# A change to a kernel

A Trainium2 kernel in Tile for eight cores. Each change is traced through the code before it is run; then its result is given, and at the end why.

## The inputs

From the reference program:

~~~python
kernel_name = 'mk_adaln_d1_jaxref_r8_867e32'
_drawn_inputs = setup_float32
def setup_float32(seed: int=0):
    np.random.seed(seed)
    _w = jnp.asarray
    def _L0_attn_setup():
        import jax, jax.numpy as jnp
        import numpy as np
        import math
        D_MODEL = 128
        NUM_HEADS = 16
        D_K = D_MODEL // NUM_HEADS
        B, S = (2, 256)
        def _linear_weight(key, out_f, in_f):
            return jax.random.normal(key, (out_f, in_f), jnp.float32) * math.sqrt(2.0 / in_f)
        key = jax.random.key(0)
        ks = jax.random.split(key, 5)
        x = jax.random.normal(ks[0], (B, S, D_MODEL), jnp.float32)
        return {'x': x, 'Wq': _linear_weight(ks[1], D_MODEL, D_MODEL), 'bq': jnp.zeros((D_MODEL,), jnp.float32), 'Wk': _linear_weight(ks[2], D_MODEL, D_MODEL), 'bk': jnp.zeros((D_MODEL,), jnp.float32), 'Wv': _linear_weight(ks[3], D_MODEL, D_MODEL), 'bv': jnp.zeros((D_MODEL,), jnp.float32), 'Wo': _linear_weight(ks[4], D_MODEL, D_MODEL), 'bo': jnp.zeros((D_MODEL,), jnp.float32)}
    _L0_attn_in = _L0_attn_setup()
    def _L0_ffn_setup():
        import jax, jax.numpy as jnp
        import numpy as np
        B, T, E = (2, 256, 128)
        NEXP, TOPK, INTER = (8, 2, 176)
        key = jax.random.key(0)
        ks = jax.random.split(key, 5)
        s = 0.02
        return {'x': jax.random.normal(ks[0], (B, T, E), dtype=jnp.float32), 'gate_w': jax.random.normal(ks[1], (NEXP, E), dtype=jnp.float32) * s, 'wg': jax.random.normal(ks[2], (NEXP, INTER, E), dtype=jnp.float32) * s, 'wu': jax.random.normal(ks[3], (NEXP, INTER, E), dtype=jnp.float32) * s, 'wd': jax.random.normal(ks[4], (NEXP, E, INTER), dtype=jnp.float32) * s}
    _L0_ffn_in = _L0_ffn_setup()
    _L0_c = _w((lambda *s: np.random.randn(*s).astype(np.float32) * 0.05)(16, 128))
    _L0_wmod = _w((lambda *s: np.random.randn(*s).astype(np.float32) * 0.05)(128, 6 * 128) * 128 ** (-0.5))
    _d = {'L0_attn_x': _L0_attn_in['x'], 'L0_attn_Wq': _L0_attn_in['Wq'], 'L0_attn_bq': _L0_attn_in['bq'], 'L0_attn_Wk': _L0_attn_in['Wk'], 'L0_attn_bk': _L0_attn_in['bk'], 'L0_attn_Wv': _L0_attn_in['Wv'], 'L0_attn_bv': _L0_attn_in['bv'], 'L0_attn_Wo': _L0_attn_in['Wo'], 'L0_attn_bo': _L0_attn_in['bo'], 'L0_ffn_gate_w': _L0_ffn_in['gate_w'], 'L0_ffn_wg': _L0_ffn_in['wg'], 'L0_ffn_wu': _L0_ffn_in['wu'], 'L0_ffn_wd': _L0_ffn_in['wd'], 'L0_c': _L0_c, 'L0_wmod': _L0_wmod}
    _x0 = _d['L0_attn_x']
    _d['L0_attn_x'] = jax.random.normal(jax.random.fold_in(jax.random.key(0), 1), (16, 512, 128), dtype=_x0.dtype)
    del _x0
    return _d
def setup_float32(seed=0):
    import zlib
    import numpy as np
    out = dict(_drawn_inputs(seed))
    spreads = {'L0_attn_bq': (0.0, 0.687),
     'L0_attn_bk': (0.0, 0.8),
     'L0_attn_bv': (0.0, 0.1),
     'L0_attn_bo': (0.0, 0.327)}
    factors = {'L0_ffn_gate_w': 8.0, 'L0_ffn_wg': 8.0, 'L0_ffn_wu': 8.0, 'L0_ffn_wd': 8.0}
    for name, (base, spread) in spreads.items():
        noise = np.random.default_rng([zlib.crc32(name.encode()), seed]).standard_normal(out[name].shape)
        drawn = base * np.exp(spread * noise) if base else spread * noise
        out[name] = jnp.asarray(drawn.astype(out[name].dtype))
    for name, factor in factors.items():
        out[name] = (out[name] * factor).astype(out[name].dtype)
    return out
def setup_inputs():
    return {k: jnp.asarray(v).astype(jnp.bfloat16) for k, v in setup_float32(0).items()}
~~~

## The kernel

This version passes the check below.

~~~python
import concourse.tile as tile
import concourse.bass as bass
from concourse import mybir
from concourse.masks import make_identity
BF = mybir.dt.bfloat16
F32 = mybir.dt.float32
ACTF = mybir.ActivationFunctionType
ALU = mybir.AluOpType
D = 128
NH = 16
DK = 8
NE = 8
INTER = 176
NI = NE * INTER
NCH = NI // 128
EPS = 1e-5
SCALE = 8.0 ** -0.5
NDV = 6
CORES = ("core_a", "core_b", "hbm")
def input_shard_spec():
    return {
        "L0_attn_x": (CORES, None, None),
        "L0_c": (CORES, None),
    }
def kernel(tc, ins, outs):
    nc = tc.nc
    out = outs[0]
    x, c = ins["L0_attn_x"], ins["L0_c"]
    groups = [list(range(8))]
    with (
        tc.sbuf_pool(name="const", bufs=1) as cp,
        tc.sbuf_pool(name="work", bufs=2) as wp,
        tc.sbuf_pool(name="ffn", bufs=3) as fp,
        tc.sbuf_pool(name="probs", bufs=4) as pp,
        tc.psum_pool(name="ps_s", bufs=4) as ps_s,
        tc.psum_pool(name="ps_pv", bufs=1) as ps_pv,
        tc.psum_pool(name="ps_m", bufs=3) as ps_m,
        tc.manual_schedule(),
    ):
        x_sb = cp.tile([128, 2, 4, D], BF, name="x_sb")
        xv = x[:, :, :].rearrange("b (p j) d -> p b j d", p=128)
        cT = cp.tile([128, 2], BF, name="cT")
        wq_sb = cp.tile([128, D], BF, name="wq_sb")
        wk_sb = cp.tile([128, D], BF, name="wk_sb")
        wv_sb = cp.tile([128, D], BF, name="wv_sb")
        wo_sb = cp.tile([128, D], BF, name="wo_sb")
        wmod_sb = cp.tile([128, 6 * D], BF, name="wmod_sb")
        bqk = cp.tile([128, 2], BF, name="bqk")
        bvT = cp.tile([128, 1], BF, name="bvT")
        boT = cp.tile([128, 1], BF, name="boT")
        wg_sb = cp.tile([128, NCH, D], BF, name="wg_sb")
        wu_sb = cp.tile([128, NCH, D], BF, name="wu_sb")
        wd_sb = cp.tile([128, NE, INTER], BF, name="wd_sb")
        gw_sb = cp.tile([NE, D], BF, name="gw_sb")
        nc.sync.dma_start(out=x_sb[:, 0], in_=xv[:, 0])
        nc.scalar.dma_start(out=cT[:], in_=c[:, :].rearrange("b d -> d b"))
        nc.scalar.dma_start(out=wmod_sb[:], in_=ins["L0_wmod"][:, :])
        nc.sync.dma_start(out=wk_sb[:], in_=ins["L0_attn_Wk"][:, :])
        nc.sync.dma_start(out=wq_sb[:], in_=ins["L0_attn_Wq"][:, :])
        nc.sync.dma_start(out=wv_sb[:], in_=ins["L0_attn_Wv"][:, :])
        nc.sync.dma_start(out=bqk[:, 1:2], in_=ins["L0_attn_bk"][:].unsqueeze(1))
        nc.sync.dma_start(out=bqk[:, 0:1], in_=ins["L0_attn_bq"][:].unsqueeze(1))
        nc.sync.dma_start(out=bvT[:], in_=ins["L0_attn_bv"][:].unsqueeze(1))
        nc.sync.dma_start(out=x_sb[:, 1], in_=xv[:, 1])
        nc.sync.dma_start(out=wg_sb[:], in_=ins["L0_ffn_wg"][:, :, :].flatten_outer_dims().rearrange("(p k) d -> p k d", p=128))
        nc.sync.dma_start(out=wu_sb[:], in_=ins["L0_ffn_wu"][:, :, :].flatten_outer_dims().rearrange("(p k) d -> p k d", p=128))
        nc.sync.dma_start(out=wo_sb[:], in_=ins["L0_attn_Wo"][:, :])
        nc.sync.dma_start(out=boT[:], in_=ins["L0_attn_bo"][:].unsqueeze(1))
        nc.sync.dma_start(out=wd_sb[:], in_=ins["L0_ffn_wd"][:, :, :].rearrange("e o i -> o e i"))
        nc.sync.dma_start(out=gw_sb[:], in_=ins["L0_ffn_gate_w"][:, :])
        def psm(shape=(128, 512), dt=F32):
            return ps_m.tile(list(shape), dt, name="m", tag="m")
        wz = cp.tile([128, 512], BF, name="wz")
        nc.vector.memset(wz[:], 0.0)
        tl = cp.tile([128, 1], F32, name="tl")
        nc.scalar.activation(tl[:], wz[:, 0:1], ACTF.Tanh)
        nhalf = cp.tile([128, 8], F32, name="nhalf")
        nc.vector.memset(nhalf[:], -0.5)
        id_f = cp.tile([128, 128], F32, name="id_f")
        make_identity(nc, id_f[:])
        id_b = cp.tile([128, 128], BF, name="id_b")
        nc.gpsimd.tensor_copy(id_b[:], id_f[:])
        hmask = cp.tile([128, NH], F32, name="hmask")
        nc.vector.tensor_reduce(hmask[:], id_f[:].rearrange("p (h d) -> p h d", h=NH), mybir.AxisListType.X, ALU.add)
        Vaug = cp.tile([128, 2, 4, NH, DK + 1], BF, name="Vaug")
        KM = [cp.tile([128, NH, 512], BF, name=f"KM{b}") for b in range(2)]
        QT = cp.tile([128, 2, 512], BF, name="QT")
        KT = cp.tile([128, 2, 512], BF, name="KT")
        warm_ps = ps_pv.tile([128, 512], F32, name="pv", tag="pv")
        def warm(n):
            for _ in range(n):
                nc.tensor.matmul(warm_ps[:], lhsT=wz[:, 0:128], rhs=wz[:], start=True, stop=True, skip_group_check=True)
        warm(6)
        def ln_stats(src4, n, name):
            st = wp.tile([128, n, 6], F32, name=name + "_st")
            mv = wp.tile([128, n, 2], F32, name=name + "_mv")
            rs = wp.tile([128, n], F32, name=name + "_rs")
            for j0 in range(0, n, 2):
                j1 = min(j0 + 2, n)
                for j in range(j0, j1):
                    nc.vector.bn_stats(out=st[:, j], in_=src4[:, j])
                for j in range(j0, j1):
                    nc.vector.bn_aggr(out=mv[:, j], in_=st[:, j])
                nc.vector.tensor_scalar_add(rs[:, j0:j1], mv[:, j0:j1, 1], EPS)
                nc.gpsimd.tensor_tensor(rs[:, j0:j1], rs[:, j0:j1], nhalf[:, j0:j1], ALU.pow)
            return mv, rs
        def ln_apply(src4, n, mv, rs, name, eng):
            z = wp.tile([128, n, D], F32, name=name + "_z")
            for j in range(n):
                eng.tensor_scalar(z[:, j], src4[:, j], mv[:, j, 0:1], rs[:, j:j + 1], ALU.subtract, ALU.mult)
            return z
        mvrs0 = ln_stats(x_sb[:, 0], 4, "ln1")
        c_t = cp.tile([128, 2], F32, name="c_t")
        nc.scalar.activation(c_t[:], cT[:], ACTF.Tanh, scale=0.5)
        wmod_f = cp.tile([128, 6 * D], F32, name="wmod_f")
        nc.scalar.copy(wmod_f[:, 0:256], wmod_sb[:, 0:256])
        silT = cp.tile([128, 2], F32, name="silT")
        nc.vector.scalar_tensor_tensor(silT[:], c_t[:], 1.0, cT[:], ALU.add, ALU.mult)
        nc.vector.tensor_scalar_mul(silT[:], silT[:], 0.5)
        nc.gpsimd.tensor_copy(wmod_f[:, 256:], wmod_sb[:, 256:])
        nc.gpsimd.memset(KM[0][:, NDV:].bitcast(F32), 0.0)
        nc.gpsimd.memset(Vaug[:, :, :, :, DK:DK + 1], 1.0)
        modT = cp.tile([128, 4, 2], F32, name="modT")
        def mod_mm(js):
            ps = psm()
            for k, j in enumerate(js):
                nc.tensor.matmul(ps[:, 2 * k:2 * k + 2], lhsT=wmod_f[:, j * D:(j + 1) * D], rhs=silT[:], start=True, stop=True, skip_group_check=True)
            return ps
        wqkvT = cp.tile([128, 3, D], BF, name="wqkvT")
        ps = psm([128, 3, 128], BF)
        for i, w in ((1, wk_sb), (0, wq_sb), (2, wv_sb)):
            nc.tensor.transpose(ps[:, i], w[:], id_b[:])
        nc.scalar.copy(wqkvT[:], ps[:])
        pm = mod_mm((0, 1))
        warm(1)
        mv0, rs0 = mvrs0
        z0 = wp.tile([128, 4, D], F32, name="ln1_z")
        nb0 = cp.tile([128, 4], F32, name="nb0")
        for j0 in (0, 2):
            nc.vector.scalar_tensor_tensor(nb0[:, j0:j0 + 2], mv0[:, j0:j0 + 2, 0], -1.0, rs0[:, j0:j0 + 2], ALU.mult, ALU.mult)
            nc.vector.tensor_scalar(z0[:, j0], x_sb[:, 0, j0], mv0[:, j0, 0:1], rs0[:, j0:j0 + 1], ALU.subtract, ALU.mult)
            nc.scalar.activation(z0[:, j0 + 1], x_sb[:, 0, j0 + 1], ACTF.Identity, bias=nb0[:, j0 + 1:j0 + 2], scale=rs0[:, j0 + 1:j0 + 2])
        nc.vector.tensor_copy(modT[:, 0], pm[:, 0:2])
        nc.vector.tensor_scalar_add(modT[:, 1], pm[:, 2:4], 1.0)
        def zT_of(z, n):
            ps = psm()
            for j in range(n):
                nc.tensor.transpose(ps[:, j * 128:(j + 1) * 128], z[:, j], id_f[:])
            return ps
        def km(h, c0=0, c1=512):
            nc.vector.tensor_scalar_mul(KM[0][:, h, c0:c1], KT[:, 0, c0:c1], hmask[:, h:h + 1])
        def km_dma(b, h):
            nc.sync.dma_start(out=KM[b][DK * h:DK * h + DK, h], in_=KT[DK * h:DK * h + DK, b])
        def v_proj(b, hT):
            ps = psm()
            for j in range(4):
                nc.tensor.matmul(ps[:, j * 128:(j + 1) * 128], lhsT=hT[:, j * 128:(j + 1) * 128], rhs=wqkvT[:, 2], start=True, stop=True, skip_group_check=True)
            (nc.scalar.copy if b == 0 else nc.vector.tensor_copy)(
                Vaug[:, b, :, :, 0:DK], ps[:].rearrange("p (j h d) -> p j h d", j=4, h=NH))
        def bank():
            return ps_s.tile([128, 512], F32, name="S", tag="S")
        zb = [bank(), bank()]
        for j in range(4):
            nc.tensor.transpose(zb[j // 2][:, (j % 2) * 128:(j % 2) * 128 + 128], z0[:, j], id_f[:])
        hT0 = wp.tile([128, 512], BF, name="hT")
        nc.scalar.activation(hT0[:, 0:256], zb[0][:, 0:256], ACTF.Identity, bias=modT[:, 0, 0:1], scale=modT[:, 1, 0:1])
        nc.vector.tensor_scalar(hT0[:, 256:512], zb[1][:, 0:256], modT[:, 1, 0:1], modT[:, 0, 0:1], ALU.mult, ALU.add)
        pm2 = mod_mm((3, 4, 2, 5))
        kb = [bank(), psm()]
        qb = [bank(), psm()]
        for c in range(2):
            nc.tensor.matmul(kb[c][:, 0:256], lhsT=wqkvT[:, 1], rhs=hT0[:, c * 256:c * 256 + 256], start=True, stop=True, skip_group_check=True)
            nc.tensor.matmul(qb[c][:, 0:256], lhsT=wqkvT[:, 0], rhs=hT0[:, c * 256:c * 256 + 256], start=True, stop=True, skip_group_check=True)
        nc.scalar.activation(KT[:, 0, 0:256], kb[0][:, 0:256], ACTF.Identity, bias=bqk[:, 1:2])
        nc.vector.tensor_scalar_add(QT[:, 0, 0:256], qb[0][:, 0:256], bqk[:, 0:1])
        nc.scalar.activation(KT[:, 0, 256:512], kb[1][:, 0:256], ACTF.Identity, bias=bqk[:, 1:2])
        km(0, 0, 256)
        km(0, 256, 512)
        v_proj(0, hT0)
        for h in range(1, NDV):
            km(h)
        for h in range(NDV, NH):
            km_dma(0, h)
        nc.vector.tensor_scalar_add(QT[:, 0, 256:512], qb[1][:, 0:256], bqk[:, 0:1])
        for c in range(4):
            nc.gpsimd.memset(KM[1][:, 4 * c:4 * c + 4].bitcast(F32), 0.0)
        def place(chunk, u):
            n_kt = 4 // chunk[2]
            per = 4 // n_kt
            return u // per, n_kt * (u % per), n_kt, chunk[2] * 128
        def qk(chunk, u):
            b, j0, nj = chunk
            h, k0, n_kt, W = place(chunk, u)
            S = bank()
            for ki in range(n_kt):
                nc.tensor.matmul(
                    S[:, ki * W:(ki + 1) * W], lhsT=KM[b][:, h, (k0 + ki) * 128:(k0 + ki + 1) * 128],
                    rhs=QT[:, b, j0 * 128:j0 * 128 + W], start=True, stop=True, skip_group_check=True)
            return S
        def exp(S):
            P = pp.tile([128, 512], BF, name="P", tag="P")
            nc.scalar.activation(P[:], S[:], ACTF.Exp, scale=SCALE)
            return P
        def pvmm(chunk, u, P, pv):
            b, j0, nj = chunk
            h, k0, n_kt, W = place(chunk, u)
            for ki in range(n_kt):
                for j in range(nj):
                    nc.tensor.matmul(pv[:, j, h], lhsT=P[:, ki * W + j * 128:ki * W + (j + 1) * 128], rhs=Vaug[:, b, k0 + ki, h],
                                     start=(u == 0 and ki == 0 and j == 0), stop=(k0 + ki == 3), skip_group_check=True)
        def normalise(chunk, pv):
            nj = chunk[2]
            rec = wp.tile([128, nj, NH], F32, name="rec", tag="rec")
            nc.vector.reciprocal(rec[:], pv[:, :, :, DK])
            O = wp.tile([128, nj, D], BF, name="O", tag="O")
            nc.vector.tensor_tensor(O[:].rearrange("p j (h d) -> p j h d", h=NH), pv[:, :, :, 0:DK],
                                    rec[:].unsqueeze(3).to_broadcast([128, nj, NH, DK]), ALU.mult)
            return O
        def qkv1():
            mv, rs = ln_stats(x_sb[:, 1], 4, "ln1")
            yield 2
            z = ln_apply(x_sb[:, 1], 4, mv, rs, "ln1", nc.vector)
            yield 1.5
            ps = psm()
            for j in range(4):
                nc.tensor.transpose(ps[:, j * 128:(j + 1) * 128], z[:, j], id_f[:])
            hT = wp.tile([128, 512], BF, name="hT")
            nc.vector.tensor_scalar(hT[:], ps[:], modT[:, 1, 1:2], modT[:, 0, 1:2], ALU.mult, ALU.add)
            yield 1.5
            for i, dst in ((1, KT), (0, QT)):
                ps = psm()
                nc.tensor.matmul(ps[:], lhsT=wqkvT[:, i], rhs=hT[:], start=True, stop=True)
                nc.vector.tensor_scalar_add(dst[:, 1], ps[:], bqk[:, i:i + 1])
                if i == 1:
                    for h in range(NH):
                        km_dma(1, h)
                yield 1
            v_proj(1, hT)
            yield 1
        W_ = {}
        def weights():
            nc.vector.tensor_copy(modT[:, 2], pm2[:, 0:2])
            nc.vector.tensor_scalar_add(modT[:, 3], pm2[:, 2:4], 1.0)
            graw = cp.tile([128, 4], F32, name="graw")
            nc.vector.tensor_copy(graw[:], pm2[:, 4:8])
            gabs = cp.tile([128, 4], F32, name="gabs")
            nc.vector.scalar_tensor_tensor(gabs[:], graw[:], -1.0, graw[:], ALU.mult, ALU.max)
            nc.vector.tensor_scalar_max(gabs[:], gabs[:], 0.25)
            gsg = cp.tile([128, 4], F32, name="gsg")
            nc.vector.tensor_scalar(gsg[:], graw[:], 0.0, 2.0, ALU.is_ge, ALU.mult)
            gcl = cp.tile([128, 4], F32, name="gcl")
            nc.vector.scalar_tensor_tensor(gcl[:], gsg[:], -1.0, gabs[:], ALU.add, ALU.mult)
            yield 1
            W_["wgT"] = cp.tile([128, NCH, 128], BF, name="wgT")
            W_["wuT"] = cp.tile([128, NCH, 128], BF, name="wuT")
            for nm, src in (("wgT", wg_sb), ("wuT", wu_sb)):
                for k0 in range(0, NCH, 4):
                    n = min(4, NCH - k0)
                    ps = psm([128, 4, 128], BF)
                    for k in range(n):
                        nc.tensor.transpose(ps[:, k], src[:, k0 + k], id_b[:])
                    nc.vector.tensor_copy(W_[nm][:, k0:k0 + n], ps[:, 0:n])
                    yield 0.8
            wos = cp.tile([128, 2, 128], BF, name="wos")
            for b in range(2):
                nc.vector.tensor_scalar_mul(wos[:, b], wo_sb[:], gcl[:, b:b + 1])
            yield 1
            W_["woT"] = woT = cp.tile([128, 2, 128], BF, name="woT")
            ps = psm([128, 2, 128], BF)
            for b in range(2):
                nc.tensor.transpose(ps[:, b], wos[:, b], id_b[:])
            nc.vector.tensor_copy(woT[:], ps[:])
            W_["xr"] = xr = cp.tile([128, 2, 4, D], F32, name="xr")
            yield 1
            ps = psm()
            for b in range(2):
                nc.tensor.matmul(ps[:, b:b + 1], lhsT=woT[:, b], rhs=bvT[:], start=True, stop=True, skip_group_check=True)
            gbo = cp.tile([128, 2], F32, name="gbo")
            nc.vector.scalar_tensor_tensor(gbo[:], gcl[:, 0:2], boT[:, 0:1], ps[:, 0:2], ALU.mult, ALU.add)
            gbx = cp.tile([128, 2, 128], F32, name="gbx")
            for b in range(2):
                nc.gpsimd.tensor_copy(gbx[:, b], gbo[:, b:b + 1].to_broadcast([128, 128]))
            yield 1.5
            ps = psm([128, 2, 128])
            for b in range(2):
                nc.tensor.transpose(ps[:, b], gbx[:, b], id_f[:])
            gbr = cp.tile([128, 2, 128], F32, name="gbr")
            nc.vector.tensor_copy(gbr[:], ps[:])
            for b in range(2):
                nc.gpsimd.tensor_tensor(xr[:, b], x_sb[:, b], gbr[:, b:b + 1].to_broadcast([128, 4, D]), ALU.add)
            yield 1
            ps = psm([128, 8], BF)
            nc.tensor.transpose(ps[:], gw_sb[:], id_b[0:8, 0:8])
            W_["gwT"] = cp.tile([128, NE], F32, name="gwT")
            nc.vector.tensor_copy(W_["gwT"][:], ps[:])
            W_["wdT"] = cp.tile([128, 2, NCH, 128], BF, name="wdT")
            W_["gcl"] = gcl
            yield from down_weights(0)
        def down_weights(b):
            wds = cp.tile([128, NI], BF, name=f"wds{b}")
            nc.vector.tensor_scalar_mul(wds[:], wd_sb[:].rearrange("p e i -> p (e i)"), W_["gcl"][:, 2 + b:3 + b])
            wdv = wds[:].rearrange("p (q k) -> p k q", k=NCH)
            yield 1.2
            for k0 in range(0, NCH, 4):
                n = min(4, NCH - k0)
                ps = psm([128, 4, 128], BF)
                for k in range(n):
                    nc.tensor.transpose(ps[:, k], wdv[:, k0 + k], id_b[:])
                nc.vector.tensor_copy(W_["wdT"][:, b, k0:k0 + n], ps[:, 0:n])
                yield 0.8
        ov = out[:, :, :].rearrange("(r b) (p j) d -> b p r j d", b=2, j=4)
        def gather(b, j0, nj, yout):
            every = cp.tile([128, 8, nj * D], BF, name=f"every{b}{j0}")
            with tc.collective(replica_groups=groups, shared_outs=[every[:]], sems=1) as cc:
                (recv,) = cc.sems
                inc = cc.remote_dma_broadcast_einops(every[:], yout[:].rearrange("p j d -> p (j d)"), remote_sem=recv, repeat="R p f -> S p R f")
                cc.wait_inc(recv, inc, acquire=[every[:]])
            nc.sync.dma_start(out=ov[b][:, :, j0:j0 + nj], in_=every[:].rearrange("p r (j d) -> p r j d", j=nj))
        def ffn(chunk, O, last):
            b, j0, nj = chunk
            T = nj * 128
            ps = psm([128, T], BF)
            for j in range(nj):
                nc.tensor.transpose(ps[:, j * 128:(j + 1) * 128], O[:, j], id_b[:])
            OT = wp.tile([128, T], BF, name="OT", tag="OT")
            nc.vector.tensor_copy(OT[:], ps[:])
            yield 1
            x2 = wp.tile([128, nj, D], F32, name="x2", tag="x2")
            ps = psm()
            for j in range(nj):
                nc.tensor.matmul(ps[:, j * 128:(j + 1) * 128], lhsT=OT[:, j * 128:(j + 1) * 128], rhs=W_["woT"][:, b], start=True, stop=True, skip_group_check=True)
            nc.vector.tensor_tensor(x2[:], ps[:, 0:T].rearrange("p (j d) -> p j d", j=nj), W_["xr"][:, b, j0:j0 + nj], ALU.add)
            mv, rs = ln_stats(x2, nj, "ln2")
            yield 2
            z = ln_apply(x2, nj, mv, rs, "ln2", nc.vector)
            yield 1
            ps = zT_of(z, nj)
            h2f = wp.tile([128, T], F32, name="h2f", tag="h2f")
            nc.vector.tensor_scalar(h2f[:], ps[:, 0:T], modT[:, 3, b:b + 1], modT[:, 2, b:b + 1], ALU.mult, ALU.add)
            h2b = wp.tile([128, T], BF, name="h2b", tag="h2b")
            if last:
                nc.scalar.activation(h2b[:], ps[:, 0:T], ACTF.Identity, bias=modT[:, 2, b:b + 1], scale=modT[:, 3, b:b + 1])
            else:
                nc.gpsimd.tensor_copy(h2b[:], h2f[:])
            yield 1.5
            ps = psm()
            for j in range(nj):
                nc.tensor.matmul(ps[:, j * 8:(j + 1) * 8], lhsT=h2f[:, j * 128:(j + 1) * 128], rhs=W_["gwT"][:], start=True, stop=True, skip_group_check=True)
            sc = wp.tile([128, nj, 8], F32, name="sc", tag="sc")
            nc.vector.tensor_copy(sc[:], ps[:, 0:nj * 8].rearrange("p (j e) -> p j e", j=nj))
            top = wp.tile([128, nj, 8], F32, name="top", tag="top")
            for j in range(nj):
                nc.vector.max(out=top[:, j], in_=sc[:, j])
            dm = wp.tile([128, nj], F32, name="dm", tag="dm")
            nc.vector.tensor_tensor(dm[:], top[:, :, 0], top[:, :, 1], ALU.subtract)
            yield 1
            KP = 256 // T
            HT = fp.tile([128, NCH, T], BF, name="HT", tag=f"HT{nj}", bufs=2)
            Gb = wp.tile([128, T], BF, name="Gb", tag="Gb")
            live = []
            def gu(k):
                n = min(KP, NCH - k)
                pgu = psm([128, 2, KP, T])
                for i in range(n):
                    nc.tensor.matmul(pgu[:, 0, i], lhsT=W_["wgT"][:, k + i], rhs=h2b[:], start=True, stop=True, skip_group_check=True)
                for i in range(n):
                    nc.tensor.matmul(pgu[:, 1, i], lhsT=W_["wuT"][:, k + i], rhs=h2b[:], start=True, stop=True, skip_group_check=True)
                live.append((k, n, pgu))
            def act():
                k, n, pgu = live.pop(0)
                tg = fp.tile([128, KP, T], F32, name="tg", tag="tg")
                nc.scalar.activation(tg[:, 0:n], pgu[:, 0, 0:n], ACTF.Tanh, scale=0.5)
                sg = fp.tile([128, KP, T], F32, name="sg", tag="sg")
                nc.vector.scalar_tensor_tensor(sg[:, 0:n], tg[:, 0:n], 1.0, pgu[:, 0, 0:n], ALU.add, ALU.mult)
                Hr = fp.tile([128, KP, T], BF, name="Hr", tag="Hr", bufs=4)
                nc.vector.tensor_tensor(Hr[:, 0:n], pgu[:, 1, 0:n], sg[:, 0:n], ALU.mult)
                return k, n, Hr
            def gated(k, n, Hr):
                (nc.vector if last else nc.gpsimd).tensor_tensor(
                    HT[:, k:k + n], Hr[:, 0:n], Gb[:].unsqueeze(1).to_broadcast([128, n, T]), ALU.mult)
            gu(0)
            th = wp.tile([128, nj], F32, name="thg", tag="thg")
            nc.scalar.activation(th[:], dm[:], ACTF.Tanh, scale=0.5)
            pr = wp.tile([128, nj, 2], F32, name="pr", tag="pr")
            nc.vector.tensor_scalar(pr[:, :, 0], th[:], 0.25, 0.25, ALU.mult, ALU.add)
            nc.vector.tensor_scalar(pr[:, :, 1], th[:], -0.25, 0.25, ALU.mult, ALU.add)
            gate = wp.tile([128, nj, 8], F32, name="gate", tag="gate")
            g2 = wp.tile([128, nj, 8], F32, name="g2", tag="g2")
            for j in range(nj):
                nc.vector.tensor_scalar(gate[:, j], sc[:, j], top[:, j, 0:1], pr[:, j, 0:1], ALU.is_equal, ALU.mult)
                nc.vector.tensor_scalar(g2[:, j], sc[:, j], top[:, j, 1:2], pr[:, j, 1:2], ALU.is_equal, ALU.mult)
            gx = wp.tile([128, nj, 8, 16], BF, name="gx", tag="gx")
            for j in range(nj):
                nc.vector.tensor_tensor(gx[:, j], gate[:, j].unsqueeze(2).to_broadcast([128, 8, 16]), g2[:, j].unsqueeze(2).to_broadcast([128, 8, 16]), ALU.add)
            yield 1
            gu(KP)
            r0 = act()
            yield 1
            ps = psm([128, T], BF)
            for j in range(nj):
                nc.tensor.transpose(ps[:, j * 128:(j + 1) * 128], gx[:, j].rearrange("p e i -> p (e i)"), id_b[:])
            nc.vector.tensor_copy(Gb[:], ps[:])
            gated(*r0)
            for k in range(2 * KP, NCH, KP):
                gu(k)
                gated(*act())
                yield 0.75
            gated(*act())
            yield 0.2 if last else 2
            yps = psm([128, nj, 128])
            for j in range(nj):
                for k in range(NCH):
                    nc.tensor.matmul(yps[:, j], lhsT=HT[:, k, j * 128:(j + 1) * 128], rhs=W_["wdT"][:, b, k], start=(k == 0), stop=(k == NCH - 1), skip_group_check=True)
            yout = cp.tile([128, nj, D], BF, name=f"y{b}{j0}")
            nc.vector.tensor_tensor(yout[:], yps[:], x2[:], ALU.add)
            yield 1
            gather(b, j0, nj, yout)
            yield 0
        chunks = [(0, 0, 2), (0, 2, 2), (1, 0, 2), (1, 2, 1), (1, 3, 1)]
        units = []
        for n, ch in enumerate(chunks):
            nu = 16 * ch[2]
            units += [(n, u, nu) for u in range(nu)]
        streams = []
        def start(gen, credit=0.0):
            streams.append([gen, credit])
        def pump(budget):
            for st in list(streams):
                st[1] += budget
                while st[1] > 0:
                    try:
                        st[1] -= next(st[0])
                    except StopIteration:
                        streams.remove(st)
                        break
        pvs = {}
        prev = None
        start(weights(), -2.0)
        start(qkv1(), -3.0)
        def do_pv(item):
            n, u, nu, P = item
            ch = chunks[n]
            if u == 0:
                pvs[n] = ps_pv.tile([128, ch[2], NH, DK + 1], F32, name="pv", tag="pv")
            pvmm(ch, u, P, pvs[n])
            if u == nu - 1:
                O = normalise(ch, pvs[n])
                start(ffn(ch, O, n == len(chunks) - 1), -0.9 if n < len(chunks) - 1 else 0.0)
        LOOK = 3
        Ss = [qk(chunks[n], u) for n, u, _ in units[:LOOK]]
        for g, (n, u, nu) in enumerate(units):
            if n == 1 and u == 12:
                start(down_weights(1))
            if g + LOOK < len(units):
                n2, u2, _ = units[g + LOOK]
                Ss.append(qk(chunks[n2], u2))
            P = exp(Ss.pop(0))
            if prev is not None:
                do_pv(prev)
            prev = (n, u, nu, P)
            pump(0.5 if nu == 32 else 0.65)
        do_pv(prev)
        while streams:
            pump(0.5)
~~~

## The check

Each version is built for the chip and then run in the instruction-level simulator with its race detector on. The run must end, and the outputs must be finite and agree with the reference within bounds. A version can fail by a data race, a semaphore race, a deadlock, NaN or inf, wrong values, a read of memory that it has not written, or a refusal by the build. The simulator fills memory that was never written with NaN and refuses most reads of bytes that still belong to an earlier tile. Tile gives a tile its slot at its first write; tiles of one tag take their slots in the order in which the code first writes them, while other ready work may be reordered; a deadlock over slots is found when the kernel is built.

## Change 1, to the kernel above

~~~diff
--- before.py
+++ after.py
@@ -3,6 +3,8 @@
 from concourse import mybir
 from concourse.masks import make_identity
 BF = mybir.dt.bfloat16
+I32 = mybir.dt.int32
+U8 = mybir.dt.uint8
 F32 = mybir.dt.float32
 ACTF = mybir.ActivationFunctionType
 ALU = mybir.AluOpType
@@ -15,6 +17,7 @@
 NCH = NI // 128
 EPS = 1e-5
 SCALE = 8.0 ** -0.5
+SMAX = 76.0
 NDV = 6
 CORES = ("core_a", "core_b", "hbm")
 def input_shard_spec():
@@ -74,6 +77,8 @@
         nc.vector.memset(wz[:], 0.0)
         tl = cp.tile([128, 1], F32, name="tl")
         nc.scalar.activation(tl[:], wz[:, 0:1], ACTF.Tanh)
+        one_f = cp.tile([128, 1], F32, name="one_f")
+        nc.vector.memset(one_f[:], 1.0)
         nhalf = cp.tile([128, 8], F32, name="nhalf")
         nc.vector.memset(nhalf[:], -0.5)
         id_f = cp.tile([128, 128], F32, name="id_f")
@@ -132,7 +137,6 @@
             nc.tensor.transpose(ps[:, i], w[:], id_b[:])
         nc.scalar.copy(wqkvT[:], ps[:])
         pm = mod_mm((0, 1))
-        warm(1)
         mv0, rs0 = mvrs0
         z0 = wp.tile([128, 4, D], F32, name="ln1_z")
         nb0 = cp.tile([128, 4], F32, name="nb0")
@@ -165,7 +169,6 @@
         hT0 = wp.tile([128, 512], BF, name="hT")
         nc.scalar.activation(hT0[:, 0:256], zb[0][:, 0:256], ACTF.Identity, bias=modT[:, 0, 0:1], scale=modT[:, 1, 0:1])
         nc.vector.tensor_scalar(hT0[:, 256:512], zb[1][:, 0:256], modT[:, 1, 0:1], modT[:, 0, 0:1], ALU.mult, ALU.add)
-        pm2 = mod_mm((3, 4, 2, 5))
         kb = [bank(), psm()]
         qb = [bank(), psm()]
         for c in range(2):
@@ -237,12 +240,18 @@
                 yield 1
             v_proj(1, hT)
             yield 1
+            yield from bounds(1)
+            yield from verdict()
         W_ = {}
         def weights():
+            pm2 = mod_mm((3, 4))
+            yield 1
             nc.vector.tensor_copy(modT[:, 2], pm2[:, 0:2])
             nc.vector.tensor_scalar_add(modT[:, 3], pm2[:, 2:4], 1.0)
+            pm2 = mod_mm((2, 5))
+            yield 1
             graw = cp.tile([128, 4], F32, name="graw")
-            nc.vector.tensor_copy(graw[:], pm2[:, 4:8])
+            nc.vector.tensor_copy(graw[:], pm2[:, 0:4])
             gabs = cp.tile([128, 4], F32, name="gabs")
             nc.vector.scalar_tensor_tensor(gabs[:], graw[:], -1.0, graw[:], ALU.mult, ALU.max)
             nc.vector.tensor_scalar_max(gabs[:], gabs[:], 0.25)
@@ -308,6 +317,62 @@
                     nc.tensor.transpose(ps[:, k], wdv[:, k0 + k], id_b[:])
                 nc.vector.tensor_copy(W_["wdT"][:, b, k0:k0 + n], ps[:, 0:n])
                 yield 0.8
+        gmax = cp.tile([NH, 2, 2], F32, name="gmax")
+        flag = cp.tile([1, 1], I32, name="flag")
+        safe_OT = cp.tile([128, 2, 512], BF, name="safe_OT")
+        safe_m = cp.tile([128, 256], U8, name="safe_m")
+        nc.gpsimd.memset(safe_OT[:], 0.0)
+        nc.gpsimd.memset(safe_m[:], 0)
+        hmb = cp.tile([128, NH], BF, name="hmb")
+        nc.vector.tensor_copy(hmb[:], hmask[:])
+        def bounds(b):
+            for i, t in enumerate((KT, QT)):
+                sq = wp.tile([128, 512], BF, name="sq", tag="sq")
+                nc.gpsimd.tensor_tensor(sq[:], t[:, b], t[:, b], ALU.mult)
+                yield 2.5
+                ps = psm()
+                nc.tensor.matmul(ps[0:NH, :], lhsT=hmb[:], rhs=sq[:], start=True, stop=True, skip_group_check=True)
+                nc.vector.tensor_reduce(gmax[:, i, b:b + 1], ps[0:NH, :], mybir.AxisListType.X, ALU.max)
+                yield 1
+        def verdict():
+            over = cp.tile([NH, 2], F32, name="over")
+            nc.vector.tensor_tensor(over[:], gmax[:, 0], gmax[:, 1], ALU.mult)
+            nc.vector.tensor_scalar(over[:], over[:], (SMAX / SCALE) ** 2, None, ALU.is_le)
+            yield 0.8
+            ps = psm()
+            nc.tensor.matmul(ps[0:1, 0:2], lhsT=one_f[0:NH, 0:1], rhs=over[:], start=True, stop=True, skip_group_check=True)
+            cnt = cp.tile([1, 1], F32, name="cnt")
+            nc.vector.tensor_reduce(cnt[:], ps[0:1, 0:2], mybir.AxisListType.X, ALU.add)
+            nc.vector.tensor_scalar(flag[:], cnt[:], 2.0 * NH - 0.5, None, ALU.is_lt)
+            yield 1
+        def shifted():
+            nc.vector.memset(safe_m[:], 1)
+            for b in range(2):
+                for j in range(4):
+                    acc = psm([128, NH, DK + 1])
+                    for h in range(NH):
+                        sp = psm()
+                        nc.tensor.matmul(sp[:], lhsT=QT[:, b, j * 128:(j + 1) * 128], rhs=KM[b][:, h], start=True, stop=True, skip_group_check=True)
+                        nm = wp.tile([128, 1], F32, name="nm", tag="nm")
+                        nc.vector.tensor_reduce(nm[:], sp[:], mybir.AxisListType.X, ALU.max)
+                        nc.vector.tensor_scalar_mul(nm[:], nm[:], -SCALE)
+                        Pq = wp.tile([128, 512], BF, name="Pq", tag="Pq")
+                        nc.scalar.activation(Pq[:], sp[:], ACTF.Exp, bias=nm[:], scale=SCALE)
+                        tp = psm([128, 4, 128], BF)
+                        for k in range(4):
+                            nc.tensor.transpose(tp[:, k], Pq[:, k * 128:(k + 1) * 128], id_b[:])
+                        PT = wp.tile([128, 4, 128], BF, name="PT", tag="PT")
+                        nc.vector.tensor_copy(PT[:], tp[:])
+                        for k in range(4):
+                            nc.tensor.matmul(acc[:, h], lhsT=PT[:, k], rhs=Vaug[:, b, k, h], start=(h == 0 and k == 0), stop=(k == 3), skip_group_check=True)
+                    rec = wp.tile([128, NH], F32, name="srec", tag="srec")
+                    nc.vector.reciprocal(rec[:], acc[:, :, DK])
+                    O = wp.tile([128, D], BF, name="sO", tag="sO")
+                    nc.vector.tensor_tensor(O[:].rearrange("p (h d) -> p h d", h=NH), acc[:, :, 0:DK],
+                                            rec[:].unsqueeze(2).to_broadcast([128, NH, DK]), ALU.mult)
+                    tp = psm([128, 128], BF)
+                    nc.tensor.transpose(tp[:], O[:], id_b[:])
+                    nc.vector.tensor_copy(safe_OT[:, b, j * 128:(j + 1) * 128], tp[:])
         ov = out[:, :, :].rearrange("(r b) (p j) d -> b p r j d", b=2, j=4)
         def gather(b, j0, nj, yout):
             every = cp.tile([128, 8, nj * D], BF, name=f"every{b}{j0}")
@@ -319,41 +384,33 @@
         def ffn(chunk, O, last):
             b, j0, nj = chunk
             T = nj * 128
+            def cost(v):
+                return 0.75 if last else v
             ps = psm([128, T], BF)
             for j in range(nj):
                 nc.tensor.transpose(ps[:, j * 128:(j + 1) * 128], O[:, j], id_b[:])
             OT = wp.tile([128, T], BF, name="OT", tag="OT")
             nc.vector.tensor_copy(OT[:], ps[:])
-            yield 1
+            nc.vector.copy_predicated(OT[:], safe_m[:, 0:T], safe_OT[:, b, j0 * 128:j0 * 128 + T])
+            yield cost(1)
             x2 = wp.tile([128, nj, D], F32, name="x2", tag="x2")
             ps = psm()
             for j in range(nj):
                 nc.tensor.matmul(ps[:, j * 128:(j + 1) * 128], lhsT=OT[:, j * 128:(j + 1) * 128], rhs=W_["woT"][:, b], start=True, stop=True, skip_group_check=True)
             nc.vector.tensor_tensor(x2[:], ps[:, 0:T].rearrange("p (j d) -> p j d", j=nj), W_["xr"][:, b, j0:j0 + nj], ALU.add)
             mv, rs = ln_stats(x2, nj, "ln2")
-            yield 2
+            yield cost(2)
             z = ln_apply(x2, nj, mv, rs, "ln2", nc.vector)
-            yield 1
+            yield cost(1)
             ps = zT_of(z, nj)
             h2f = wp.tile([128, T], F32, name="h2f", tag="h2f")
-            nc.vector.tensor_scalar(h2f[:], ps[:, 0:T], modT[:, 3, b:b + 1], modT[:, 2, b:b + 1], ALU.mult, ALU.add)
             h2b = wp.tile([128, T], BF, name="h2b", tag="h2b")
             if last:
                 nc.scalar.activation(h2b[:], ps[:, 0:T], ACTF.Identity, bias=modT[:, 2, b:b + 1], scale=modT[:, 3, b:b + 1])
-            else:
+            nc.vector.tensor_scalar(h2f[:], ps[:, 0:T], modT[:, 3, b:b + 1], modT[:, 2, b:b + 1], ALU.mult, ALU.add)
+            if not last:
                 nc.gpsimd.tensor_copy(h2b[:], h2f[:])
-            yield 1.5
-            ps = psm()
-            for j in range(nj):
-                nc.tensor.matmul(ps[:, j * 8:(j + 1) * 8], lhsT=h2f[:, j * 128:(j + 1) * 128], rhs=W_["gwT"][:], start=True, stop=True, skip_group_check=True)
-            sc = wp.tile([128, nj, 8], F32, name="sc", tag="sc")
-            nc.vector.tensor_copy(sc[:], ps[:, 0:nj * 8].rearrange("p (j e) -> p j e", j=nj))
-            top = wp.tile([128, nj, 8], F32, name="top", tag="top")
-            for j in range(nj):
-                nc.vector.max(out=top[:, j], in_=sc[:, j])
-            dm = wp.tile([128, nj], F32, name="dm", tag="dm")
-            nc.vector.tensor_tensor(dm[:], top[:, :, 0], top[:, :, 1], ALU.subtract)
-            yield 1
+            yield cost(1.5)
             KP = 256 // T
             HT = fp.tile([128, NCH, T], BF, name="HT", tag=f"HT{nj}", bufs=2)
             Gb = wp.tile([128, T], BF, name="Gb", tag="Gb")
@@ -370,15 +427,36 @@
                 k, n, pgu = live.pop(0)
                 tg = fp.tile([128, KP, T], F32, name="tg", tag="tg")
                 nc.scalar.activation(tg[:, 0:n], pgu[:, 0, 0:n], ACTF.Tanh, scale=0.5)
-                sg = fp.tile([128, KP, T], F32, name="sg", tag="sg")
-                nc.vector.scalar_tensor_tensor(sg[:, 0:n], tg[:, 0:n], 1.0, pgu[:, 0, 0:n], ALU.add, ALU.mult)
-                Hr = fp.tile([128, KP, T], BF, name="Hr", tag="Hr", bufs=4)
-                nc.vector.tensor_tensor(Hr[:, 0:n], pgu[:, 1, 0:n], sg[:, 0:n], ALU.mult)
+                Hr = fp.tile([128, KP, T], BF, name="Hr", tag="Hr", bufs=6)
+                if drained:
+                    ub = fp.tile([128, KP, T], BF, name="ub", tag="ub")
+                    nc.scalar.copy(ub[:, 0:n], pgu[:, 1, 0:n])
+                    sg = fp.tile([128, KP, T], BF, name="sgb", tag="sgb")
+                    nc.vector.scalar_tensor_tensor(sg[:, 0:n], tg[:, 0:n], 1.0, pgu[:, 0, 0:n], ALU.add, ALU.mult)
+                    nc.vector.tensor_tensor(Hr[:, 0:n], ub[:, 0:n], sg[:, 0:n], ALU.mult)
+                else:
+                    sg = fp.tile([128, KP, T], F32, name="sg", tag="sg")
+                    nc.vector.scalar_tensor_tensor(sg[:, 0:n], tg[:, 0:n], 1.0, pgu[:, 0, 0:n], ALU.add, ALU.mult)
+                    nc.vector.tensor_tensor(Hr[:, 0:n], pgu[:, 1, 0:n], sg[:, 0:n], ALU.mult)
                 return k, n, Hr
             def gated(k, n, Hr):
-                (nc.vector if last else nc.gpsimd).tensor_tensor(
+                (nc.vector if last and k + n == NCH else nc.gpsimd).tensor_tensor(
                     HT[:, k:k + n], Hr[:, 0:n], Gb[:].unsqueeze(1).to_broadcast([128, n, T]), ALU.mult)
+            ps = psm()
+            for j in range(nj):
+                nc.tensor.matmul(ps[:, j * 8:(j + 1) * 8], lhsT=h2f[:, j * 128:(j + 1) * 128], rhs=W_["gwT"][:], start=True, stop=True, skip_group_check=True)
+            sc = wp.tile([128, nj, 8], F32, name="sc", tag="sc")
+            nc.vector.tensor_copy(sc[:], ps[:, 0:nj * 8].rearrange("p (j e) -> p j e", j=nj))
+            top = wp.tile([128, nj, 8], F32, name="top", tag="top")
+            for j in range(nj):
+                nc.vector.max(out=top[:, j], in_=sc[:, j])
+            dm = wp.tile([128, nj], F32, name="dm", tag="dm")
+            nc.vector.tensor_tensor(dm[:], top[:, :, 0], top[:, :, 1], ALU.subtract)
             gu(0)
+            yield cost(1)
+            gu(KP)
+            ready = [act()]
+            yield 0.75
             th = wp.tile([128, nj], F32, name="thg", tag="thg")
             nc.scalar.activation(th[:], dm[:], ACTF.Tanh, scale=0.5)
             pr = wp.tile([128, nj, 2], F32, name="pr", tag="pr")
@@ -392,16 +470,19 @@
             gx = wp.tile([128, nj, 8, 16], BF, name="gx", tag="gx")
             for j in range(nj):
                 nc.vector.tensor_tensor(gx[:, j], gate[:, j].unsqueeze(2).to_broadcast([128, 8, 16]), g2[:, j].unsqueeze(2).to_broadcast([128, 8, 16]), ALU.add)
-            yield 1
-            gu(KP)
-            r0 = act()
-            yield 1
+            gu(2 * KP)
+            ready.append(act())
+            yield 0.75
+            gu(3 * KP)
+            ready.append(act())
+            yield 0.75
             ps = psm([128, T], BF)
             for j in range(nj):
                 nc.tensor.transpose(ps[:, j * 128:(j + 1) * 128], gx[:, j].rearrange("p e i -> p (e i)"), id_b[:])
             nc.vector.tensor_copy(Gb[:], ps[:])
-            gated(*r0)
-            for k in range(2 * KP, NCH, KP):
+            for r in ready:
+                gated(*r)
+            for k in range(4 * KP, NCH, KP):
                 gu(k)
                 gated(*act())
                 yield 0.75
@@ -411,6 +492,8 @@
             for j in range(nj):
                 for k in range(NCH):
                     nc.tensor.matmul(yps[:, j], lhsT=HT[:, k, j * 128:(j + 1) * 128], rhs=W_["wdT"][:, b, k], start=(k == 0), stop=(k == NCH - 1), skip_group_check=True)
+                if j < nj - 1:
+                    yield 0.75
             yout = cp.tile([128, nj, D], BF, name=f"y{b}{j0}")
             nc.vector.tensor_tensor(yout[:], yps[:], x2[:], ALU.add)
             yield 1
@@ -422,6 +505,7 @@
             nu = 16 * ch[2]
             units += [(n, u, nu) for u in range(nu)]
         streams = []
+        drained = []
         def start(gen, credit=0.0):
             streams.append([gen, credit])
         def pump(budget):
@@ -445,12 +529,20 @@
             pvmm(ch, u, P, pvs[n])
             if u == nu - 1:
                 O = normalise(ch, pvs[n])
-                start(ffn(ch, O, n == len(chunks) - 1), -0.9 if n < len(chunks) - 1 else 0.0)
+                start(ffn(ch, O, n == len(chunks) - 1), (-0.9 if n else -3.0) if n < len(chunks) - 1 else 0.0)
         LOOK = 3
+        GU = 4
+        GENG = (mybir.EngineType.PE, mybir.EngineType.Activation, mybir.EngineType.DVE)
         Ss = [qk(chunks[n], u) for n, u, _ in units[:LOOK]]
         for g, (n, u, nu) in enumerate(units):
-            if n == 1 and u == 12:
+            if n == 0 and u == 8:
+                start(bounds(0))
+            if n == 1 and u == 20:
                 start(down_weights(1))
+            if n == 1 and u == GU:
+                unsafe = nc.values_load(flag[0:1, 0:1], engines=GENG, min_val=0, max_val=1)
+                with tc.If(unsafe != 0):
+                    shifted()
             if g + LOOK < len(units):
                 n2, u2, _ = units[g + LOOK]
                 Ss.append(qk(chunks[n2], u2))
@@ -458,7 +550,8 @@
             if prev is not None:
                 do_pv(prev)
             prev = (n, u, nu, P)
-            pump(0.5 if nu == 32 else 0.65)
+            pump(0.5 if nu == 32 else 0.6)
+        drained.append(True)
         do_pv(prev)
         while streams:
             pump(0.5)
~~~

### Trace

1. The diff, hunk by hunk.
   - Dtypes I32 and U8, and the constant SMAX, are new.
   - `one_f` [128,1] F32 is new, set by a memset.
   - `warm(1)` goes, and the early `pm2 = mod_mm((3, 4, 2, 5))` goes.
   - `qkv1` gains `yield from bounds(1)` and `yield from verdict()`.
   - `weights` makes two `mod_mm` calls, each in a tag "m" bank.
   - `gmax`, `flag`, `safe_OT`, `safe_m` and `hmb` are new, as are the generators `bounds` and `verdict` and the function `shifted`.
   - `ffn` gains `copy_predicated` and `cost`, with the router matmul moved and the `gu`/`act` pipeline reordered. `Hr` gets 6 buffers, and `ub`/`sgb` are used when `drained`.
   - The down projection yields between j's.
   - The main loop starts `bounds(0)` at n=0, u=8, moves `down_weights(1)` to u=20, and at n=1, u=GU=4 loads `flag` and opens a `tc.If`. The last budget is 0.6, and `drained` is appended at the end.

2. `weights` and pm2. `mod_mm((3, 4))` fills columns 0:4. The code reads 0:2 and 2:4, so modT[2] and modT[3] keep their meaning. `mod_mm((2, 5))` fills columns 0:4 again, and `graw` reads 0:4, giving gcl[0:2] from j=2 and gcl[2:4] from j=5, as before. `wmod_f[:, 256:]` was written earlier by GpSimd. This hunk holds.

3. `bounds`. `lhsT=hmb[:]` is [128,16] and `rhs=sq[:]` is [128,512], so the output is ps[0:16, 512], one 2 KiB bank. `hmb` is copied from `hmask`, which was reduced earlier. `sq` is written by GpSimd from SBUF tiles only, which its lack of PSUM access permits. `gmax[:, i, b:b + 1]` is written for both i and b. Shapes and engines are legal.

4. `verdict`. `over` [16,2] is written from gmax[:,0] and gmax[:,1]. The matmul contracts over 16 partitions with `one_f[0:NH, 0:1]`. `cnt` reduces two columns, and `flag` becomes 1 when cnt is under 31.5, with 32 as the all-safe count. The arithmetic is right, and the only write to `flag` is in this generator's last segment: `nc.vector.tensor_scalar(flag[:], cnt[:], 2.0 * NH - 0.5, None, ALU.is_lt)`. `flag` has no memset, although `safe_OT` and `safe_m` both have one.

5. Question: is that line issued before `nc.values_load(flag[0:1, 0:1], ...)`? The order comes from `pump`: each stream gains the budget, and a segment runs while its credit is positive, then pays its yield. Streams do not share credit. `qkv1` starts at -3.0. While chunks 0 and 1 run, nu is 32 and the budget is 0.5. So a segment runs at the first pump k with -3 + 0.5k greater than the sum of earlier yields.

6. The yields ahead of the flag line, counted:
   - `ln_stats` 2, `ln_apply` 1.5, transposes and hT 1.5, K projection 1, Q projection 1, `v_proj` 1: sum 8.
   - `bounds(1)`: 2.5, 1, 2.5, 1: sum 15.
   - First half of `verdict`: 0.8, sum 15.8.

   First trip: the `ln_stats` segment needs k=7 (0.5 above 0). Middle: `v_proj` needs 0.5k - 3 above 7, so k=21. The `over` segment needs it above 15, so k=37 (15.5). The flag segment needs it above 15.8, so k=38 (16.0).

7. The pumps before the load. Chunk 0 gives 32 units, so n=1, u=4 is g=36. The `if n == 1 and u == GU` block stands before the `pump` of that trip, so pumps have run for g=0 to 35, which is 36. Credit gained is -3 + 18 = 15. Fifteen yields' worth is already spent by the end of `bounds(1)`, leaving exactly 0, and `while st[1] > 0` does not advance. So at the load not even `over` has been written; that comes at the end of g=36, and `flag` at the end of g=37. The load is issued ahead of the only write by two trips.

8. Can the load still see the later write? Tile builds dependencies from the accesses traced so far: a read followed in the code by a write is a write-after-read, so the write waits for the read. No earlier writer exists to order the load after. `flag` sits in a bufs=1 pool under its own name and has no slot before a write. The load therefore reads bytes that nothing wrote. This is certain, since python fixes the trace order independently of data or timing.

9. `bounds(0)` starts at g=8 with credit 0, and its fourth segment needs 0.5k above 6, so k=13, the pump at g=20. gmax for b=0 is in time; only the b=1 chain and `verdict` are late.

10. `shifted` under the If. KM[1], QT and KT for b=1 are issued by pump 21 or earlier, and Vaug too. `acc` is 16*9*4 = 576 bytes, in one bank. `acc`, `sp` and `tp` use the three "m" buffers. `start=(h == 0 and k == 0)` clears the bank's bits once, and later heads overwrite disjoint columns, which is the idiom the Trainium skill gives for groups sharing a bank. `ffn` of chunk 0 starts at -3.0 at g=32 and after four pumps is at -1.0, so it holds no bank. Nothing worse is found here.

11. `copy_predicated` in `ffn`: the mask is `safe_m[:, 0:T]` with T at most 256, the data `safe_OT[:, b, j0*128:...]` ends at 512 at most, and all start at partition 0. Both tiles are memset before. This closes.

12. The `ffn` pipeline. For T=256, KP=1: gu(0), gu(1), act, gu(2), act, gu(3), act, then k=4..10, and one final act: 11 gu and 11 act. For T=128, KP=2: k = 0, 2, 4, 6, 8, 10, the last with n=1; six of each. Three `ready` Hr tiles plus the next fit in 6 buffers. The `gated` test `k + n == NCH` hits once, on the last group. Counts agree.

13. Weighing. The sums, masks and pipeline counts hold. The one certain fault is that `flag` is loaded after 36 pumps while its write needs 38. It would be met on every schedule, whatever the inputs. The forecast is a read of memory never written; a refusal by the build over the same read is the lesser possibility.

Verdict before the run: it reads memory that it has not written, or goes out of bounds (chance of passing: 4 in 100).

### Result

The version read memory that it had not written, or went out of bounds.

~~~text
concourse.bass_interp.WorkerFailure: Worker process crashed during simulation: 1 (exit code 1), 2 (exit code 1), 3 (exit code 1), 4 (exit code 1), 5 (exit code 1), 6 (exit code 1), 7 (exit code 1), 8 (exit code 1)
Worker 1 raised RuntimeError: Attempt to read data for sbuf tensor flag_270 (id: 44) accessed memory that's uninitialized
(The other workers' errors are in this exception's `raised`, and on stderr.)
~~~

## Trying a fix

Steps 4 to 8 found this: the uninitialized read of `flag_270` is the `values_load` at pump count 36, against a write in pump 38. A repair must place the load after the write of `flag` and before `copy_predicated` of chunk 0; a memset of `flag` would only blind the guard.

~~~diff
--- before.py
+++ after.py
@@ -532,5 +532,5 @@
                 start(ffn(ch, O, n == len(chunks) - 1), (-0.9 if n else -3.0) if n < len(chunks) - 1 else 0.0)
         LOOK = 3
-        GU = 4
+        GU = 6
         GENG = (mybir.EngineType.PE, mybir.EngineType.Activation, mybir.EngineType.DVE)
         Ss = [qk(chunks[n], u) for n, u, _ in units[:LOOK]]
~~~

With `GU = 6` the load stands at g=38, after 38 pumps, so the write of `flag` at g=37 precedes it. Chunk 0's `ffn` reaches credit 0 at g=37 and runs only in the pump of g=38, after the `tc.If`, so its `copy_predicated` still sees the result of `shifted`. No stream holds a tag "m" bank there. The margin is one trip on each side; what remains is a second fault in the branch or the tail. Chance of passing: 85 in 100.

The patched version passed the check.

The run confirms that the read of unwritten bytes is gone and that no second fault stops this program; the patched version was not run on a chip, and no run is shown to take the branch. The patch cures the fault, giving up only two trips of earliness. "The margin is one trip on each side" is false: at u=5 the load still stands before the write, and at u=7 it stands after chunk 0's `copy_predicated`, so u=6 is the sole trip that fits. Smaller yields in `bounds`, with `GU = 4` kept, could also put the write before the load; that was not run.

## Why change 1 failed

The rule that decides: a load can depend only on writes traced before it, since Tile tracks accesses in the order in which the code makes them. That follows from how Tile builds dependencies, and both runs bear it out. Before the change nothing needed protecting: the kernel had neither the load nor its writer.

On a chip, not run, the branch would follow leftover bytes, so the overflow guard would not work, though these inputs might still give right values.

The trace in hindsight. The forecast was right, and steps 4 and 6 to 8 decided it. Step 9 is wrong in one clause, that the b=1 chain is late: the last segment of `bounds(1)` needs -3+0.5k > 14, so k=35, the pump ending g=34, and `gmax` for b=1 is written before the load, as step 7 already implies. Only the two segments of `verdict()` come after it. The first result settles step 13's remaining doubt: the build accepted the kernel and the simulator stopped at the read. The patched version passed with the load two trips later. Whether `shifted()` itself computes correctly stays open, as nothing printed shows the branch being taken.

To carry over. When a change places a load at a fixed loop trip but leaves its writer in a credit-paced generator, sum that generator's yields and compare the trip of the write with the trip of the load, and their order within the trip where the two are the same.
